# A change to a kernel

A Trainium2 kernel in raw Bass. Each change is traced through the code before it is run; then its result is given, and at the end why.

## The inputs

The reference program's inputs, by name, type and shape:

~~~text
x: float32 [10000, 512]
src: int32 [5000]
dst: int32 [5000]
edge_attr_64: float32 [5000, 64]
L0_gnn_W_e: float32 [64, 512]
L0_gnn_b_e: float32 [512]
L0_gnn_W1: float32 [512, 1024]
L0_gnn_b1: float32 [1024]
L0_gnn_g1: float32 [1024]
L0_gnn_beta1: float32 [1024]
L0_gnn_W2: float32 [1024, 512]
L0_gnn_b2: float32 [512]
L0_gnn_g2: float32 [512]
L0_gnn_beta2: float32 [512]
L0_gnn_eps: float32 []
L0_ffn_controller: float32 [512, 16, 4]
L0_ffn_f1: float32 [512, 16, 4, 32]
L0_ffn_f2: float32 [16, 4, 32, 512]
~~~

## The kernel

This version passes the check below. Parts that the changes do not touch are left out, as marked.

~~~python
import numpy as np
import concourse.bass as bass
from concourse import mybir
from contextlib import ExitStack
F32 = mybir.dt.float32
F32R = mybir.dt.float32r
I32 = mybir.dt.int32
ALU = mybir.AluOpType
ACT = mybir.ActivationFunctionType
AX = mybir.AxisListType
N, H = 10000, 512
E, ED = 5000, 64
P = 128
KH = H // P
# ... lines 15 to 19 left out
EU = 8
# ... lines 21 to 23 left out
NCH = N // CW
# ... lines 25 to 28 left out
ES = NE * NS
GB = P // GT
TB = 8
BW = TB * P
NB = -(-N // BW)
QB = ES // GT
UB = 3
def wait_apart(eng, met, *waits):
    found = [(sem, value if isinstance(value, int) else eng.to_reg(value)) for sem, value in waits]
    eng.wait_ge(*met)
    for sem, value in found:
        eng.wait_ge(sem, value)
def edge_aggregate(nc, sem, psum, ident, x, src, dst, edge_attr, W_e, b_e, agg, W1, w1):
    with ExitStack() as ctx:
# ... lines 43 to 46 left out
        before = sb("before", [P, P])
# ... lines 48 to 86 left out
        def tile_of(it, u):
            it, u = it + u // EU, u % EU
            rows = ER if isinstance(it, int) and it * EU + u == ET else P
            return it * EU + u, u, rows, it
        def turns(eng, turn):
            turn(0, False)
            with eng.Fori(1, TURNS - 2) as it:
# ... lines 94 to 96 left out
        def exists(it, u):
            return not isinstance(it, int) or it * EU + u <= ET
        def used(t, u, n):
            earlier = [v for v in range(EU) if v % n == u % n]
            back = n if u >= n else EU - max(earlier) + u
            return 0 if isinstance(t, int) and t < back else t - back + 1
        def all_zero(eng):
            for i in range(ZQ):
                eng.wait_ge(zeroed[i], 16 * len(pieces[i::ZQ]))
        def static0(value):
            return isinstance(value, int) and value == 0
        def load(eng, it, u):
            t, u, p, it = tile_of(it, u)
            if not (isinstance(it, int) and it == 0):
                wait_apart(eng, (const, CONST), (ix, t - EU + 1), (gat[u], it * 16), (tpr, t - EU + 1))
            e0 = t * P
            eng.dma_start(scol[u][0:p, :], src[bass.ds(e0, p)].rearrange("(p a) -> p a", a=1)).then_inc(ld[u], 16)
            eng.dma_start(dcol[u][0:p, :], dst[bass.ds(e0, p)].rearrange("(p a) -> p a", a=1)).then_inc(ld[u], 16)
            eng.dma_start(drow[u][0:p, 0:p], dst[bass.ds(e0, p)].rearrange("(a p) -> a p", a=1).to_broadcast([p, p])).then_inc(ld[u], 16)
            eng.dma_start(ea[u][0:p, :], edge_attr[bass.ds(e0, p), :]).then_inc(ld[u], 16)
        with nc.Block() as block:
            @block.sync
            def _(sp):
# ... lines 120 to 126 left out
                def turn(it, last):
                    for u in range(EU):
                        if exists(it, u + EU):
                            load(sp, it, u + EU)
                    if isinstance(it, int) and it == 0:
# ... lines 132 to 136 left out
            def _(act):
                def attributes(it, u):
                    t, u, p, it = tile_of(it, u)
                    act.wait_ge(tpr, t + 1)
                    if not (isinstance(it, int) and it == 0):
                        act.wait_ge(emr, t - EU + 1)
                    nc.scalar.activation(eaT[0:ED, u, 0:p], tp[u % 2][0:ED, 0:p], ACT.Copy).then_inc(etr, 1)
                def turn(it, last):
                    for u in range(EU):
                        t, _, p, _ = tile_of(it, u)
                        if exists(it, u + 1):
                            attributes(it, u + 1)
                        act.wait_ge(prr, t + 1)
                        if not (isinstance(it, int) and it == 0):
# ... lines 151 to 153 left out
                        if not (isinstance(it, int) and it == 0):
# ... lines 155 to 162 left out
            def _(pool):
# ... lines 164 to 168 left out
                nc.gpsimd.iota(trash[:, :], pattern=[[0, 1]], base=N, channel_multiplier=1,
# ... lines 170 to 175 left out
                def gather(it, u):
                    t, u, p, it = tile_of(it, u)
                    free = [] if isinstance(it, int) and it == 0 else [(xnr, t - EU + 1)]
                    wait_apart(pool, (const, CONST), (ld[u], (it + 1) * 64), *free)
# ... lines 180 to 186 left out
                def scatter(it, u):
                    t, u, p, it = tile_of(it, u)
                    earlier = [] if isinstance(t, int) and t == 0 else [(sca, t * 16)]
# ... lines 190 to 198 left out
                def turn(it, last):
                    for u in range(EU):
                        scatter(it, u)
                        if exists(it, u + EU):
                            gather(it, u + EU)
                        if exists(it, u + ROOTS):
# ... lines 205 to 207 left out
            def _(dve):
                dve.wait_ge(const, CONST)
                def tile(it, u):
                    t, u, p, it = tile_of(it, u)
                    first = isinstance(it, int) and it == 0
# ... lines 213 to 243 left out
                def turn(it, last):
                    for u in range(EU):
                        tile(it, u)
                    if isinstance(it, int) and it == TURNS - 2:
# ... lines 248 to 253 left out
            def _(pe):
# ... lines 255 to 269 left out
                def turn(it, last):
                    for u in range(EU):
                        if exists(it, u + 1):
# ... lines 273 to 290 left out
def gnn_up(nc, sem, psum, ident, mhalf, x, agg, w1, b1, eps, h1T, stats1, W2, w2):
    with ExitStack() as ctx:
# ... lines 293 to 318 left out
        def chunks(eng, body):
            body(1, 1)
            body(2, 0)
            with eng.Fori(1, (NCH - 2) // 2) as it:
                body(it * 2 + 1, 1)
                body(it * 2 + 2, 0)
            body(NCH - 1, 1)
        def static(c, least):
            return isinstance(c, int) and c < least
        with nc.Block() as block:
            @block.sync
            def _(sp):
# ... lines 331 to 348 left out
                with sp.Fori(0, (NCH - 4) // 2) as it:
# ... lines 350 to 360 left out
            def _(pool):
# ... lines 362 to 365 left out
                def body(c, b):
                    root(c, b)
                    if isinstance(c, int) and c <= 2:
                        half = range((c - 1) * KF // 2, c * KF // 2)
                        pool.wait_ge(w2ld, 16)
                        for k in half:
                            nc.gpsimd.tensor_copy(w2["hi"][:, k, :], w2["whole"][:, k, :]).then_inc(w2h, 1)
                        for k in half:
                            pool.wait_ge(w2h, k + 1)
                            nc.gpsimd.tensor_tensor(w2["lo"][:, k, :], w2["whole"][:, k, :],
                                                    w2["hi"][:, k, :].bitcast(F32), ALU.subtract).then_inc(w2l, 1)
                chunks(pool, body)
                pool.wait_ge(w2l, KF)
            @block.vector
            def _(dve):
# ... lines 381 to 383 left out
                def prepare(c, b):
                    if b == 0:
                        dve.wait_ge(ldx[0], (c // 2 + 1) * 32 if isinstance(c, int) else (c + 2) * 16)
# ... lines 387 to 419 left out
                def body(c, b):
                    prepare(c, b)
                    stats(c - 1, 1 - b, 0, 4)
                    low(c, b)
                    stats(c - 1, 1 - b, 4, KF)
                chunks(dve, body)
# ... lines 426 to 428 left out
            def _(act):
# ... lines 430 to 436 left out
                def evict(c, b, m0, m1):
                    if not static(c, 2) and m0 == 0:
                        if b == 0:
                            act.wait_ge(sto[0], (c // 2) * 16 if isinstance(c, int) else c * 8)
# ... lines 441 to 448 left out
                def body(c, b):
                    evict(c - 1, 1 - b, 0, 4)
                    high(c, b)
                    evict(c - 1, 1 - b, 4, KF)
                chunks(act, body)
                evict(NCH - 1, 1, 0, KF)
            @block.tensor
            def _(pe):
# ... lines 457 to 473 left out
                def body(c, b):
                    multiply(c - 1, 1 - b, 0, 4)
                    turn(c, b)
                    multiply(c - 1, 1 - b, 4, KF)
                chunks(pe, body)
# ... lines 479 to 491 left out
def gnn_down(nc, sem, psum, mhalf, h1T, g1, beta1, w2, b2, h2T, stats1, stats2):
    with ExitStack() as ctx:
# ... lines 494 to 512 left out
        def static(c, least):
            return isinstance(c, int) and c < least
        def chunks(eng, body):
            body(0, 0)
            body(1, 1)
            with eng.Fori(1, NCH // 2) as it:
                body(it * 2, 0)
                body(it * 2 + 1, 1)
        def half(c, b, of):
            return (c - b) * (of // 2) + of
        with nc.Block() as block:
            @block.sync
            def _(sp):
# ... lines 526 to 538 left out
                with sp.Fori(0, NCH // 2 - 1) as it:
# ... lines 540 to 552 left out
            def _(dve):
# ... lines 554 to 569 left out
                with dve.Fori(1, NCH // 2) as it:
# ... lines 571 to 577 left out
            def _(act):
# ... lines 579 to 602 left out
                with act.Fori(1, NCH // 2) as it:
# ... lines 604 to 617 left out
def mixture(nc, sem, psum, ident, mhalf, x, h2T, x1d, g2, beta2, controller, f1, f2, out, stats2):
    with ExitStack() as ctx:
# ... lines 620 to 623 left out
        cts = sb("controller_s", [P, KH, ES])
        yT = sb("yT", [P, KH, ES, TB * GB])
        ibd = sb("inner_bd", [P, NE, TB, NS, GB])
        pT = sb("perm_T", [ES, TB, P], F32R)
        pn = [sb(f"perm_new{i}", [ES, P], F32R) for i in range(2)]
        gc, bc = sb("g2c", [P, KH]), sb("beta2c", [P, KH])
        mv2, ve2, rs2 = sb("mv2", [P, KH, 2]), sb("ve2", [P, KH]), sb("rs2", [P, KH])
        sc, sh = sb("scale2", [P, KH]), sb("shift2", [P, KH])
        h2 = [sb(f"h2in{i}", [P, KH, 2 * P]) for i in range(2)]
        gT = sb("gT", [P, KH, 2 * P])
        x1 = [sb(f"x1_{i}", [P, H]) for i in range(2)]
        st, mv = sb("st2", [P, 6]), sb("mvx", [P, 2])
        ve, rs = sb("vex", [P, 1]), sb("rsx", [P, 1])
        xn = sb("xn2", [P, H])
        xhi = [sb(f"xn2_hi{i}", [P, H], F32R) for i in range(2)]
        xlo = [sb(f"xn2_lo{i}", [P, H], F32R) for i in range(2)]
        xT = sb("xn2_T", [P, KH, P])
        lg, mx = sb("logits", [ES, P]), sb("logits_max", [ES, GB])
        tie = sb("tie", [ES, GT])
        pbd = sb("perm_bd", [P, ES, GB], F32R)
        rbd = sb("back_bd", [P, QB, P], F32R)
        ihi = [sb(f"inter_hi{i}", [P, H], F32R) for i in range(UB)]
        ilo = [sb(f"inter_lo{i}", [P, H], F32R) for i in range(UB)]
        x1b = [sb(f"x1_back{i}", [P, H]) for i in range(2)]
        rep = sb("rep", [ES, QB * P], F32R)
        repf = x1b[0][0:ES, :]
        pidx, pq = sb("pidx", [P, 1], I32), sb("pq", [P, 2], I32)
        pqf = sb("pqf", [P, 2])
        gid, tgid = sb("gid", [P, GB]), x1b[1][:, 0:P]
        mtg, mrt = sb("mask_token_group", [P, GB]), sb("mask_row_token", [P, P])
        bA, bB, bD, bF = psum[0], psum[1], psum[3:5], psum[7]
        bI = [psum[2], psum[5], psum[6]]
        bL, bP = bB[0:ES, 0:P], bB[:, 0:ES]
        wld, wctl, wf1, wf2 = sem("norm2_loaded"), sem("controller_loaded"), sem("f1_loaded"), sem("f2_loaded")
        nrm = [sem(n) for n in ("h2_agg", "h2_var_eps", "h2_rstd", "scale2_ready", "mean_scaled2", "shift2_ready")]
        cst, cstv = sem("ffn_const"), sem("ffn_const_v")
        ldh = [sem(f"h2_loaded{i}") for i in range(2)]
        ldx = [sem(f"x_loaded{i}") for i in range(2)]
        x1s = [sem(f"x1_stored{i}") for i in range(2)]
        ldb = [sem(f"x1_back_loaded{i}") for i in range(2)]
        ots = [sem(f"out_stored{i}") for i in range(2)]
        gr, t1, x1r = sem("g_ready"), sem("g_transposed"), sem("x1_ready")
        bst, bag, vpe, rst = sem("x1_stats"), sem("x1_meanvar"), sem("x1_var_eps"), sem("x1_rstd")
        xnr, xhr, xlr, t2, xTr = sem("xn2_ready"), sem("xn2_hi_r"), sem("xn2_lo_r"), sem("xn2_transposed"), sem("xn2T_ready")
        pnr = sem("perm_new_ready")
        lgp, lgr, mxr, pTr = sem("logits_psum"), sem("logits_ready"), sem("max_ready"), sem("permT_ready")
        ptp, pbr, yp, yr = sem("perm_transposed"), sem("perm_bd_ready"), sem("y_psum"), sem("y_ready")
        inp, inv, ina = sem("inner_psum"), sem("inner_ready_v"), sem("inner_ready_a")
        rp, rr, ip, ihr, ilr = sem("r_psum"), sem("r_ready"), sem("inter_psum"), sem("inter_hi_r"), sem("inter_lo_r")
        fp, otr = sem("final_psum"), sem("out_ready")
# ... lines 674 to 720 stand in the diff
                      bD[h][32 * s:32 * s + 32, :].rearrange("p (e j g) -> p e j g", e=8, g=GB), *more)
        def unit_of(kb, u):
            return kb * UNITS + u
        def freed(kb, u):
            if u >= UB:
                return unit_of(kb, u - UB) + 1
            if static(kb, 1):
                return 0
            return (kb - 1) * UNITS + max(v for v in range(UNITS) if v % UB == u % UB) + 1
        with nc.Block() as block:
            @block.sync
            def _(sp):
                with nc.allow_non_contiguous_dma(reason="vectors by channel"):
                    sp.dma_start(gc[:, :], g2.rearrange("(m p) -> p m", p=P)).then_inc(wld, 16)
                    sp.dma_start(bc[:, :], beta2.rearrange("(m p) -> p m", p=P)).then_inc(wld, 16)
                    sp.dma_start(cts[:, :, :], controller.rearrange("(k p) e s -> p k (e s)", p=P)).then_inc(wctl, 16)
                def load_h(k, p):
                    pair = k * (TB // 2) + p
                    if not static(pair, 2):
                        sp.wait_ge(gr, (pair - 1) * KH)
                    sp.dma_start(h2[p % 2][:, :, :], h2T[:, :, bass.ds(row(k, 2 * p), 2 * P)].rearrange("m p n -> p m n"))\
                        .then_inc(ldh[p % 2], 16)
                def load_x(k, j):
                    t = k * TB + j
                    if not static(t, 2):
                        wait_apart(sp, (wld, 32), (xnr, t - 1), (x1s[j % 2], by2(t, j % 2, 16) - 16))
                    sp.dma_start(x1[j % 2][:, :], x[bass.ds(row(k, j), P), :]).then_inc(ldx[j % 2], 16)
                def store_x1(k, j):
                    t = k * TB + j
                    sp.wait_ge(x1r, t + 1)
                    sp.dma_start(x1d[bass.ds(t * P, P), :], x1[j % 2][:, :]).then_inc(x1s[j % 2], 16)
                def load_back(kb, j):
                    t = kb * TB + j
                    sp.wait_ge(x1s[j % 2], by2(t, j % 2, 16))
                    if not static(t, 2):
                        sp.wait_ge(ots[j % 2], by2(t, j % 2, 16) - 16)
                    sp.dma_start(x1b[j % 2][:, :], x1d[bass.ds(t * P, P), :]).then_inc(ldb[j % 2], 16)
                def store_out(kb, j):
                    t = kb * TB + j
# ... lines 760 to 771 stand in the diff
                        store_out(kb - 1, TB - 1)
# ... lines 773 to 784 stand in the diff
                        if what == "unit" and n % QB == 2 and n >= QB:
                            store_out(kb, n // QB - 1)
                    if k is None:
                        store_out(kb, TB - 1)
                blocks(sp, body)
                for b in range(2):
                    sp.wait_ge(ots[b], 16 * (TB // 2) * NB)
            @block.gpsimd
            def _(pool):
                nc.gpsimd.iota(pidx[:, :], pattern=[[0, 1]], base=0, channel_multiplier=1).then_inc(cst, 1)
                nc.gpsimd.iota(gid[:, :], pattern=[[1, GB]], base=0, channel_multiplier=0,
                               allow_small_or_imprecise_dtypes=True).then_inc(cst, 1)
                nc.gpsimd.iota(tgid[:, :], pattern=[[1, GB], [0, GT]], base=0, channel_multiplier=0,
                               allow_small_or_imprecise_dtypes=True).then_inc(cst, 1)
                pool.wait_ge(cst, 3)
                pool.wait_ge(cstv, 1)
                nc.gpsimd.affine_select(out=repf[:, :], in_=repf[:, :], compare_op=ALU.is_ge, fill=0.0, base=0,
                                        pattern=[[1, QB * P]], channel_multiplier=-GB).then_inc(cst, 1)
                pool.wait_ge(cst, 4)
                nc.gpsimd.affine_select(out=repf[:, :], in_=repf[:, :], compare_op=ALU.is_ge, fill=0.0, base=GB - 1,
                                        pattern=[[-1, QB * P]], channel_multiplier=GB).then_inc(cst, 1)
# ... lines 806 to 812 stand in the diff
                            nc.gpsimd.tensor_tensor(rs[:, :], ve[:, :], mhalf[:, 0:1], ALU.pow).then_inc(rst, 1)
                            free = [] if static(t, 2) else [(yp, (t - 1) * KH)]
                            wait_apart(pool, (cst, 5), (xnr, t + 1), *free)
                            nc.gpsimd.tensor_copy(xhi[n % 2][:, :], xn[:, :]).then_inc(xhr, 1)
                            pool.wait_ge(xhr, t + 1)
                            nc.gpsimd.tensor_tensor(xlo[n % 2][:, :], xn[:, :], xhi[n % 2][:, :].bitcast(F32),
                                                    ALU.subtract).then_inc(xlr, 1)
                        if what == "spread":
                            t = k * TB + n
                            free = [] if static(k, 1) else [(rp, t - TB + 1)]
                            wait_apart(pool, (cst, 5), (pnr, t + 1), *free)
                            nc.gpsimd.tensor_copy(pT[:, n, :], pn[n % 2][:, :].bitcast(F32)).then_inc(pTr, 1)
                blocks(pool, body)
            @block.vector
            def _(dve):
                nc.vector.memset(repf[:, :], 1.0).then_inc(cstv, 1)
                nc.vector.memset(ibd[:, :, :, :, :], 0.0).then_inc(cstv, 1)
                for t in range(GT):
                    nc.vector.memset(tie[:, t:t + 1], float(np.linspace(0.0, 1e-6, GT, dtype=np.float32)[t])).then_inc(cstv, 1)
                dve.wait_ge(wld, 32)
                norm_constants(nc, dve, None, gc, bc, stats2, mv2, ve2, rs2, sc, sh, nrm, KH, None)
                dve.wait_ge(cst, 5)
                nc.vector.tensor_copy(rep[:, :], repf[:, :]).then_inc(cstv, 1)
                nc.vector.tensor_scalar(pq[:, 0:1], pidx[:, :], 4, None, ALU.logical_shift_right).then_inc(cstv, 1)
                nc.vector.tensor_scalar(pq[:, 1:2], pidx[:, :], GB - 1, None, ALU.bitwise_and).then_inc(cstv, 1)
                dve.wait_ge(cstv, GT + 5)
                nc.vector.tensor_copy(pqf[:, :], pq[:, :]).then_inc(cstv, 1)
                dve.wait_ge(cstv, GT + 6)
                nc.vector.tensor_scalar(mtg[:, :], gid[:, :], pqf[:, 0:1], None, ALU.is_equal).then_inc(cstv, 1)
                nc.vector.tensor_scalar(mrt[:, :], tgid[:, :], pqf[:, 1:2], None, ALU.is_equal).then_inc(cstv, 1)
                dve.wait_ge(cstv, GT + 8)
                def new_tile(k, j):
                    t = k * TB + j
                    dve.wait_ge(t1, t + 1)
                    dve.wait_ge(ldx[j % 2], by2(t, j % 2, 16))
                    nc.vector.tensor_tensor(x1[j % 2][:, :], x1[j % 2][:, :], bA[:, :], ALU.add).then_inc(x1r, 1)
                    dve.wait_ge(x1r, t + 1)
                    nc.vector.bn_stats(st[:, :], x1[j % 2][:, :]).then_inc(bst, 1)
                    wait_apart(dve, (cstv, GT + 8), (bst, t + 1))
                    nc.vector.bn_aggr(mv[:, :], st[:, :]).then_inc(bag, 1)
                    dve.wait_ge(bag, t + 1)
                    nc.vector.tensor_scalar_add(ve[:, :], mv[:, 1:2], EPS).then_inc(vpe, 1)
                def normalize(k, j):
                    t = k * TB + j
                    dve.wait_ge(rst, t + 1)
                    if not static(t, 1):
                        dve.wait_ge(t2, t)
                        dve.wait_ge(xlr, t)
                    nc.vector.tensor_scalar(xn[:, :], x1[j % 2][:, :], mv[:, 0:1], rs[:, 0:1],
                                            ALU.subtract, ALU.mult).then_inc(xnr, 1)
                def select(k, j):
                    t = k * TB + j
                    dve.wait_ge(lgp, t + 1)
                    lg3 = lg[:, :].rearrange("p (g t) -> p g t", t=GT)
                    nc.vector.tensor_tensor(lg3, bL.rearrange("p (g t) -> p g t", t=GT),
                                            tie[:, :].unsqueeze(1).to_broadcast([ES, GB, GT]), ALU.add).then_inc(lgr, 1)
                    dve.wait_ge(lgr, t + 1)
                    nc.vector.tensor_reduce(mx[:, :], lg3, AX.X, ALU.max).then_inc(mxr, 1)
                    dve.wait_ge(mxr, t + 1)
                    if not static(t, 2):
                        dve.wait_ge(pTr, t - 1)
                        dve.wait_ge(ptp, t - 1)
                    nc.vector.tensor_tensor(pn[j % 2][:, :].rearrange("p (g t) -> p g t", t=GT), lg3,
                                            mx[:, :].unsqueeze(2).to_broadcast([ES, GB, GT]), ALU.is_equal).then_inc(pnr, 1)
                def spread(k, j):
                    t = k * TB + j
                    dve.wait_ge(ptp, t + 1)
                    if not static(t, 1):
                        dve.wait_ge(yp, t * KH)
                    nc.vector.tensor_tensor(pbd[:, :, :], bP.unsqueeze(2).to_broadcast([P, ES, GB]),
                                            mtg[:, :].unsqueeze(1).to_broadcast([P, ES, GB]), ALU.mult).then_inc(pbr, 1)
                def back_rows(kb, j):
                    t = kb * TB + j
                    dve.wait_ge(rp, t + 1)
                    if not static(t, 1):
                        dve.wait_ge(fp, t * QB)
                    nc.vector.tensor_tensor(rbd[:, :, :], bA[:, :].rearrange("p (b t) -> p b t", t=P),
                                            mrt[:, :].unsqueeze(1).to_broadcast([P, QB, P]), ALU.mult).then_inc(rr, 1)
                def inter_low(kb, u):
                    q = unit_of(kb, u)
                    dve.wait_ge(ihr, q + 1)
                    if not static(freed(kb, u), 1):
                        dve.wait_ge(fp, freed(kb, u))
                    nc.vector.tensor_tensor(ilo[u % UB][:, :], bI[u % UB][:, :], ihi[u % UB][:, :].bitcast(F32),
                                            ALU.subtract).then_inc(ilr, 1)
                def result(kb, j):
                    t = kb * TB + j
                    dve.wait_ge(fp, (t + 1) * QB)
# ... lines 901 to 914 stand in the diff
                        if what == "unit":
                            inter_low(kb, n)
                            if n % QB == 1:
                                if n >= QB:
                                    result(kb, n // QB - 1)
                                back_rows(kb, n // QB)
                        if what == "inner":
                            dve.wait_ge(inp, k * 2 + n + 1)
                            for s in range(0, NS, 2):
                                relu(nc.vector.tensor_scalar_max, n, s, 0.0).then_inc(inv, 1)
                        if what == "ends":
                            result(kb, TB - 1)
                blocks(dve, body)
            @block.scalar
            def _(act):
                act.wait_ge(nrm[5], 1)
                def nonlinear(k, p):
                    pair = k * (TB // 2) + p
                    act.wait_ge(ldh[p % 2], by2(pair, p % 2, 16))
                    if not static(pair, 1):
                        act.wait_ge(t1, pair * 2)
                    for c in range(KH):
                        nc.scalar.activation(gT[:, c, :], h2[p % 2][:, c, :], ACT.Silu, bias=sh[:, c:c + 1],
                                             scale=sc[:, c:c + 1]).then_inc(gr, 1)
                def to_yT(k, j, c):
                    t = k * TB + j
                    act.wait_ge(yp, t * KH + c + 1)
# ... lines 942 to 950 stand in the diff
                            to_yT(k, n, 0)
                            to_yT(k, n, 1)
                        if what == "sum_b":
                            to_yT(k, n, 2)
                            to_yT(k, n, 3)
                        if what == "unit":
                            q = unit_of(kb, n)
                            act.wait_ge(ip, q + 1)
                            if not static(freed(kb, n), 1):
                                act.wait_ge(fp, freed(kb, n))
                            nc.scalar.activation(ihi[n % UB][:, :], bI[n % UB][:, :], ACT.Copy).then_inc(ihr, 1)
                        if what == "turn_x":
                            t = k * TB + n
                            act.wait_ge(t2, t + 1)
                            if not static(t, 1):
# ... lines 966 to 972 stand in the diff
                            for s in range(1, NS, 2):
                                relu(nc.scalar.activation, n, s, ACT.Relu).then_inc(ina, 1)
                blocks(act, body)
            @block.tensor
            def _(pe):
                pe.wait_ge(cstv, GT + 8)
                def turn_g(k, kb, j, rowed):
                    t = k * TB + j
                    pe.wait_ge(gr, (k * (TB // 2) + j // 2 + 1) * KH)
                    if not static(t, 1):
                        pe.wait_ge(x1r, t)
                    if kb is not None and not (static(kb, 1) and rowed == 0):
                        pe.wait_ge(rr, kb * TB + rowed)
                    for c in range(KH):
                        last = nc.tensor.transpose(bA[:, c * P:(c + 1) * P],
                                                   gT[:, c, (j % 2) * P:(j % 2 + 1) * P], ident[:, :])
                    last.then_inc(t1, 1)
                def turn_x(k, j):
                    t = k * TB + j
# ... lines 992 to 999 stand in the diff
                def logits(k, j):
                    t = k * TB + j
                    pe.wait_ge(xTr, t + 1)
                    if static(t, 1):
                        pe.wait_ge(wctl, 16)
                    else:
                        pe.wait_ge(pbr, t)
                    for c in range(KH):
                        last = nc.tensor.matmul(bL, cts[:, c, :], xT[:, c, :], start=(c == 0), stop=(c == KH - 1))
# ... lines 1009 to 1015 stand in the diff
                    t = k * TB + j
                    if chunks[0] == 0:
                        pe.wait_ge(pbr, t + 1)
                        pe.wait_ge(xlr, t + 1)
                        if j == 0 and not static(k, 1):
                            pe.wait_ge(inv, k * NS)
                            pe.wait_ge(ina, k * NS)
                    for c in chunks:
                        q = t * KH + c
                        if not static(q, 2):
                            pe.wait_ge(yr, q - 1)
                        o = bD[c % 2][:, :]
                        r = pbd[:, :, :].rearrange("p e g -> p (e g)")
                        nc.tensor.matmul(o, xhi[j % 2][:, c * P:(c + 1) * P], r, start=True, stop=False)
                        nc.tensor.matmul(o, xlo[j % 2][:, c * P:(c + 1) * P], r, start=False, stop=True).then_inc(yp, 1)
                def rows(k, kb, j, turned):
                    if k is not None:
                        pe.wait_ge(x1r, k * TB + turned)
                    if not static(kb * TB + j, 1):
                        pe.wait_ge(rr, kb * TB + j)
                    pe.wait_ge(pTr, kb * TB + j + 1)
                    for b in range(QB):
                        last = nc.tensor.matmul(bA[:, b * P:(b + 1) * P], rep[:, b * P:(b + 1) * P], pT[:, j, :],
                                                start=True, stop=True)
                    last.then_inc(rp, 1)
                def inter(kb, u):
                    j, b, q = u // QB, u % QB, unit_of(kb, u)
                    if static(kb, 1) and u == 0:
                        pe.wait_ge(wf2, 16)
                    if j == 0 and b % 2 == 0:
                        pe.wait_ge(inv, kb * NS + b + 2)
                        pe.wait_ge(ina, kb * NS + b + 2)
                    if not static(freed(kb, u), 1):
                        pe.wait_ge(ilr, freed(kb, u))
                    for i in range(NS):
                        e = 4 * b + i
                        last = nc.tensor.matmul(bI[u % UB][32 * i:32 * i + 32, :],
                                                ibd[:, e, j, :, :].rearrange("p s g -> p (s g)"), f2s[:, e, :],
                                                start=True, stop=True)
                    last.then_inc(ip, 1)
                def final(kb, u):
                    j, b, q = u // QB, u % QB, unit_of(kb, u)
                    if b == 0:
                        pe.wait_ge(rr, kb * TB + j + 1)
                        if not static(kb * TB + j, 1):
                            pe.wait_ge(otr, kb * TB + j)
                    pe.wait_ge(ilr, q + 1)
                    nc.tensor.matmul(bF[:, :], rbd[:, b, :], ihi[u % UB][:, :], start=(b == 0), stop=False)
                    nc.tensor.matmul(bF[:, :], rbd[:, b, :], ilo[u % UB][:, :], start=False, stop=(b == QB - 1))\
                        .then_inc(fp, 1)
                def inner(k, h):
                    if static(k, 1):
                        pe.wait_ge(wf1, 16)
                    if h == 0:
                        pe.wait_ge(yr, (k + 1) * TB * KH)
                    for e in range(8 * h, 8 * h + 8):
                        for c in range(KH):
                            for s in range(NS):
                                es = e * NS + s
                                last = nc.tensor.matmul(
                                    bD[h][32 * s:32 * s + 32, (e % 8) * 64:(e % 8) * 64 + 64],
                                    f1s[:, c, es * FF:(es + 1) * FF], yT[:, c, es, :],
# ... lines 1078 to 1085 stand in the diff
                        if what == "select":
                            logits(k, n)
                        if what == "sum_a":
                            sums(k, n, (0, 1))
                        if what == "sum_b":
                            sums(k, n, (2, 3))
                        if what == "turn_x":
                            turn_x(k, n)
                        if what == "spread":
                            turn_p(k, n)
                        if what == "unit":
                            inter(kb, n)
                            if n % QB == 1:
                                rows(k, kb, n // QB, turned)
                                rowed += 1
                            if n >= 2:
                                final(kb, n - 2)
                        if what == "ends":
                            final(kb, n - 2)
                            final(kb, n - 1)
                        if what == "inner":
                            inner(k, n)
                blocks(pe, body)
def gnn_mixture(nc, x, src, dst, edge_attr, W_e, b_e, W1, b1, g1, beta1, W2, b2, g2, beta2, eps,
                controller, f1, f2, out):
    agg = nc.dram_tensor("aggregate", [N + TRASH, H], F32, kind="Internal").ap()
    h1T = nc.dram_tensor("h1T", [KF, P, N], F32, kind="Internal").ap()
    h2T = nc.dram_tensor("h2T", [KH, P, N], F32, kind="Internal").ap()
    x1d = nc.dram_tensor("x1", [NB * BW, H], F32, kind="Internal").ap()
    with ExitStack() as ctx:
        psum = [ctx.enter_context(nc.psum_tensor(f"bank{i}", [P, 512], F32)) for i in range(8)]
        ident = ctx.enter_context(nc.sbuf_tensor("ident", [P, P], F32))
        mhalf = ctx.enter_context(nc.sbuf_tensor("mhalf", [P, KF], F32))
        stats2 = ctx.enter_context(nc.sbuf_tensor("stats2", [P, KH, NCH * 6], F32))
        def sem(name):
            return ctx.enter_context(nc.semaphore(name))
        identity = sem("identity_ready")
        with nc.Block() as block:
            @block.gpsimd
            def _(pool):
                nc.gpsimd.memset(ident[:, :], 0.0).then_inc(identity, 1)
                pool.wait_ge(identity, 1)
                nc.gpsimd.affine_select(out=ident[:, :], in_=ident[:, :], compare_op=ALU.not_equal, fill=1.0,
                                        base=0, pattern=[[-1, P]], channel_multiplier=1).then_inc(identity, 1)
                pool.wait_ge(identity, 2)
                nc.gpsimd.memset(mhalf[:, :], -0.5).then_inc(identity, 1)
                pool.wait_ge(identity, 3)
            @block.tensor
            def _(pe):
                pe.wait_ge(identity, 3)
# ... lines 1136 to 1152 left out
def kernel(**inputs):
# ... lines 1154 to 1163 left out
    args.append(nc.dram_tensor("out_0", (N, H), F32, kind="ExternalOutput").ap())
# ... lines 1165 to 1167 left out
~~~

## The check

Each version is built for the chip and then run in the instruction-level simulator with its race detector on. The run must end, and the outputs must be finite and agree with the reference within bounds. A version can fail by a data race, a semaphore race, a deadlock, NaN or inf, wrong values, a read of memory that it has not written, or a refusal by the build. The simulator fills memory that was never written with NaN and refuses most reads of bytes that still belong to an earlier tile.

## Change 1, to the kernel above

~~~diff
--- before.py
+++ after.py
@@ -674,47 +674,56 @@
         def static(c, least):
             return isinstance(c, int) and c < least
         def row(k, j):
-            return (N - BW if isinstance(k, int) and k == NB - 1 else k * BW) + j * P
+            if isinstance(k, int) and k * TB + j >= (NB - 1) * TB:
+                return N - BW + (k - (NB - 1)) * BW + j * P
+            return k * BW + j * P
         def by2(t, par, of):
             return (t - par) * (of // 2) + of
         def blocks(eng, body):
             body(0, None)
             body(1, 0)
-            with eng.Fori(2, NB - 1) as k:
+            with eng.Fori(2, NB - 2) as k:
                 body(k, k - 1)
+            body(NB - 2, NB - 3)
             body(NB - 1, NB - 2)
             body(None, NB - 1)
-        STEPS = TB + 2
+        STEPS = TB + 1
         UNITS = TB * QB
+        def exists(k, j):
+            return k is not None and not (isinstance(k, int) and k == NB - 1 and j >= TB)
         def schedule(front, back):
+            if front is not None and static(front, 1):
+                yield "turn_g", 0
+                yield "turn_x", 0
             given = 0
             for m in range(STEPS):
                 goal = UNITS * (m + 1) // STEPS
-                units = list(range(given, goal)) if back else []
+                units = list(range(given, goal)) if back is not None else []
                 given = goal
-                if front and m < TB:
-                    yield "turn_g", m
-                if front and 1 <= m <= TB:
-                    yield "select", m - 1
-                if front and m >= 2:
-                    yield "sum_a", m - 2
+                new = m < TB and exists(front, m + 1)
+                if new:
+                    yield "turn_g", m + 1
+                if front is not None and m < TB:
+                    yield "select", m
+                if front is not None and m >= 1:
+                    yield "sum_a", m - 1
                 for u in units[:1]:
                     yield "unit", u
-                if front and m < TB:
-                    yield "turn_x", m
-                if front and m >= 2:
-                    yield "sum_b", m - 2
+                if new:
+                    yield "turn_x", m + 1
+                if front is not None and m >= 1:
+                    yield "sum_b", m - 1
                 for u in units[1:2]:
                     yield "unit", u
-                if front and 1 <= m <= TB:
-                    yield "spread", m - 1
+                if front is not None and m < TB:
+                    yield "spread", m
                 for u in units[2:]:
                     yield "unit", u
-            if front:
+            if front is not None:
                 yield "inner", 0
-            if back:
+            if back is not None:
                 yield "ends", UNITS
-            if front:
+            if front is not None:
                 yield "inner", 1
         def relu(op, h, s, *more):
             return op(ibd[32 * s:32 * s + 32, 8 * h:8 * h + 8, :, s, :],
@@ -760,12 +769,11 @@
                     sp.wait_ge(otr, t + 1)
                     sp.dma_start(out[bass.ds(row(kb, j), P), :], x1b[j % 2][:, :]).then_inc(ots[j % 2], 16)
                 def body(k, kb):
-                    if k is not None:
+                    if static(k, 1):
                         load_h(k, 0)
                         load_x(k, 0)
                         load_x(k, 1)
                         load_h(k, 1)
-                    if static(k, 1):
                         sp.dma_start(f1s[:, :, :], f1.rearrange("(k p) e s f -> p k (e s f)", p=P)).then_inc(wf1, 16)
                         sp.dma_start(f2s[:, :, :], f2.rearrange("e s f d -> (s f) e d")).then_inc(wf2, 16)
                     if kb is not None and not static(kb, 1):
@@ -773,12 +781,12 @@
                     if k is None:
                         for b in range(2):
                             sp.wait_ge(ots[b], 16 * (TB // 2) * (NB - 1))
-                    for what, n in schedule(k is not None, kb is not None):
+                    for what, n in schedule(k, kb):
                         if what == "turn_g":
                             store_x1(k, n)
-                            if 1 <= n and n + 1 < TB:
+                            if n >= 1 and exists(k, n + 1):
                                 load_x(k, n + 1)
-                            if n % 2 and n // 2 + 2 < TB // 2:
+                            if n % 2 and exists(k, n + 3):
                                 load_h(k, n // 2 + 2)
                         if what == "unit" and n % QB == 1:
                             load_back(kb, n // QB)
@@ -806,7 +814,7 @@
                 pool.wait_ge(nrm[1], 1)
                 nc.gpsimd.tensor_tensor(rs2[:, :], ve2[:, :], mhalf[:, 0:KH], ALU.pow).then_inc(nrm[2], 1)
                 def body(k, kb):
-                    for what, n in schedule(k is not None, kb is not None):
+                    for what, n in schedule(k, kb):
                         if what == "turn_g":
                             t = k * TB + n
                             pool.wait_ge(vpe, t + 1)
@@ -901,14 +909,14 @@
                     dve.wait_ge(ldb[j % 2], by2(t, j % 2, 16))
                     nc.vector.tensor_tensor(x1b[j % 2][:, :], bF[:, :], x1b[j % 2][:, :], ALU.add).then_inc(otr, 1)
                 def body(k, kb):
-                    for what, n in schedule(k is not None, kb is not None):
+                    for what, n in schedule(k, kb):
                         if what == "turn_g":
                             new_tile(k, n)
                             if n == 0:
                                 normalize(k, n)
                         if what == "select":
                             select(k, n)
-                            if n + 1 < TB:
+                            if exists(k, n + 1):
                                 normalize(k, n + 1)
                         if what == "spread":
                             spread(k, n)
@@ -942,9 +950,9 @@
                     nc.scalar.activation(yT[:, c, :, j * GB:(j + 1) * GB],
                                          bD[c % 2][:, :].rearrange("p (e g) -> p e g", g=GB), ACT.Copy).then_inc(yr, 1)
                 def body(k, kb):
-                    if k is not None:
+                    if static(k, 1):
                         nonlinear(k, 0)
-                    for what, n in schedule(k is not None, kb is not None):
+                    for what, n in schedule(k, kb):
                         if what == "sum_a":
                             if n == 0 and not static(k, 1):
                                 act.wait_ge(inp, k * 2)
@@ -966,7 +974,7 @@
                                 act.wait_ge(lgp, t)
                             nc.scalar.activation(xT[:, :, :], bB[:, :].rearrange("p (k n) -> p k n", n=P),
                                                  ACT.Copy).then_inc(xTr, 1)
-                            if n % 2 and n + 1 < TB:
+                            if n % 2 and exists(k, n + 1):
                                 nonlinear(k, n // 2 + 1)
                         if what == "inner":
                             act.wait_ge(inp, k * 2 + n + 1)
@@ -992,8 +1000,6 @@
                     pe.wait_ge(xnr, t + 1)
                     if not static(t, 1):
                         pe.wait_ge(lgr, t)
-                        if j == 0:
-                            pe.wait_ge(pbr, t)
                     for c in range(KH):
                         last = nc.tensor.transpose(bB[:, c * P:(c + 1) * P], xn[:, c * P:(c + 1) * P], ident[:, :])
                     last.then_inc(t2, 1)
@@ -1009,7 +1015,7 @@
                     last.then_inc(lgp, 1)
                 def turn_p(k, j):
                     t = k * TB + j
-                    turned = t + 2 if j + 1 < TB else t + 1
+                    turned = t + 2 if exists(k, j + 1) else t + 1
                     wait_apart(pe, (cstv, GT + 8), (pnr, t + 1), (xTr, turned))
                     nc.tensor.transpose(bP, pn[j % 2][:, :].bitcast(F32), ident[0:ES, 0:ES]).then_inc(ptp, 1)
                 def sums(k, j, chunks):
@@ -1078,8 +1084,8 @@
                                     start=(c == 0), stop=(c == KH - 1))
                     last.then_inc(inp, 1)
                 def body(k, kb):
-                    turned, rowed = 0, 0
-                    for what, n in schedule(k is not None, kb is not None):
+                    turned, rowed = (0 if static(k, 1) else 1), 0
+                    for what, n in schedule(k, kb):
                         if what == "turn_g":
                             turn_g(k, kb, n, rowed)
                             turned += 1
~~~

### Trace

1. Hunks, in order.
 - Hunk 1: `row` extends past the block end. `blocks` peels `NB - 2`. `STEPS` goes from 10 to 9. `schedule` runs `turn_g`/`turn_x` one tile ahead, into tile 8 of block k, which is tile 0 of k+1.
 - Hunks 2-3 (sync): head loads only in block 0; `load_x`/`load_h` guarded by `exists`. Touches `x1`, `h2`, `ldx`, `ldh`, `x1s`.
 - Hunk 4 (gpsimd): only the `schedule` call.
 - Hunk 5 (vector): `normalize(k, n + 1)` under `exists`.
 - Hunks 6-7 (scalar): `nonlinear` moved likewise; `gT`, `gr`.
 - Hunk 8: the `pbr` wait leaves `turn_x`; bank `bB`.
 - Hunk 9: `turned` in `turn_p`.
 - Hunk 10: PE `turned` starts at 1.

2. Constants. NB = ceil(10000/1024) = 10 and TB = 8. The shift by 4 in `pq` against `gid` gives GT = 16, so GB = 8. `relu` covers 16 experts and four 32-row strips, so ES = 64, QB = 4, UNITS = 32.

3. `row`: is tile 8 of block 8 placed at block 9's start? 8*8+8 = 72 >= 72 gives 10000-1024-1024+1024 = 8976, equal to `row(9, 0)`. The loop registers end at 7, and row(7, 8) = 8192, block 8's start. Peeling NB-2 is what makes this come out right.

4. Loads. `load_x` at turn_g n brings n+1: n=7 brings tile 8, n=8 brings tile 9, and the next block's n=1 brings its tile 2. No tile is skipped or doubled. `load_h` at n=1,3,5,7 brings pairs 2,3,4,5, the last two being the next block's 0 and 1. `(gr, (pair - 1) * KH)` protects the buffer of pair-2. In block 9 `exists(9, 8)` stops all of them.

5. `nonlinear(k, n // 2 + 1)` at turn_x 7 handles pair 4, in step 6; `turn_g(k, 8)` in step 7 waits `gr` for it. `gT` is reused after `t1 >= pair * 2`, which turn_g 7 of step 6 meets. Closed.

6. Does dropping `pbr` expose `bP` in `bB`? Tile 8's `turn_x` now follows `logits(k, 7)`, which itself waits `pe.wait_ge(pbr, t)`, covering the read of the previous perm transpose. `lgr` covers `bL`. `turn_p(k, 7)` then waits `xTr >= t + 2`, so ACT has read tile 8's transposes before `bP` is overwritten. Closed for memory.

7. `bA`: block k starts with tile 0 already turned, so `turned` = 1 is right, and `rows` waits `x1r >= k*8 + turned`. At step m that is m+2 tiles, all issued. Closed.

8. Units per step: goals 32*(m+1)//9 = 3, 7, 10, 14, 17, 21, 24, 28, 32. Steps hold units 0-2, 3-6, 7-9, 10-13, 14-16, 17-20, 21-23, 24-27, 28-31. `rows` for tile j runs at unit 4j+1: units 1 and 5 in steps 0 and 1, 9 and 13 in steps 2 and 3, 17 in step 5, 21 in step 6, 25 in step 7, 29 in step 8.

9. Pool's `spread` for tile n now sits in step n and carries `free = [] if static(k, 1) else [(rp, t - TB + 1)]`: `pT[:, n, :]` may not be overwritten until `rows(kb, n)` has run. From n=4, `rows` comes a step later than the spread that waits for it. Can Pool's later work be needed before that `rows`?

10. n=4: Pool stops at spread 4 in step 4 with turn_g 6 behind it. PE's unit 17 is the first unit of step 5, after turn_g 6, logits 5 and sum_a 4 but before turn_x 6. `rows` needs `x1r` (new_tile 6, which DVE does before `normalize(6)`), `rr` from back_rows 3 in step 3, and the preceding `inter` needs `ilr` of unit 14, from step 4. None needs Pool's turn_g 6. It closes, with a stall. n=5 has the same form: unit 21 is first in step 6, ahead of turn_x 7.

11. n=6 differs. Unit 25 is the second unit of step 7, emitted by `for u in units[1:2]`, after `yield "turn_x", m + 1` and sum_b. Unit 24, first in the step, runs no `rows` since 24 % 4 = 0. With k=1, kb=0:
 - Pool, step 6, spread 6: t = 14, waits `rp >= 7`, the seventh `rows` of block 0, at unit 25. Six have run by then.
 - Pool, step 7, turn_g 8: t = 16, would issue the `ALU.pow` raising `rst` to 17. It is behind the blocked spread on the same queue.
 - DVE, step 7: new_tile 8 and select 7, then `normalize(1, 8)` does `dve.wait_ge(rst, t + 1)` with 17.
 - PE, step 7: turn_g 8, logits 7, sum_a 6, unit 24, then turn_x 8: `pe.wait_ge(xnr, t + 1)` with 17, which that normalize raises. Unit 25 is behind it.

12. Is there a way out? `rp` is raised only in `rows`, `rst` only in Pool's turn_g, `xnr` only in `normalize`. `exists(1, 8)` is True, so turn_x 8 is emitted. The waits are on separate queues, each held in order, and the Trainium skill has engines meeting only through semaphores. The cycle is Pool on `rp`, PE on `xnr`, DVE on `rst`, back to Pool. It does not depend on timing.

13. Check against the former plan: with ten steps unit 25 fell in step 8 and spread 6 in step 7, but no turn_g or turn_x was emitted in step 8, so PE reached unit 25 without Pool's help. The look-ahead to tile 8 makes the new edge.

14. Block 0 has no units and no `rp` wait, so it runs through. Nothing in steps 3 to 7 shows a race before block 1's step 7. The forecast is a certain stop there: three engines waiting on one another, before the outputs can be compared.

Verdict before the run: it deadlocks (chance of passing: 3 in 100).

### Result

The version deadlocked.

~~~text
DeadlockException: Deadlock detected!
simulate(): machine quiescent with 7 timeline(s) still parked — deadlock:
  Core 0: PE waits for DVE, DVE waits for PL, PL waits for PE.
  The program has branches, so an instruction said to be still to come may never run.
  Core 0: PE is stuck at I-10968 (EventSemaphore, just before kernel.py:1004): xn2_ready (Sem211) is 16 and must be >= 17. DVE I-7171 (TensorScalarPtr, kernel.py:869) would add 1, but comes 1 instruction after I-7170, where DVE is stuck; 23 more instructions would add to it.
  Core 0: DVE is stuck at I-7170 (EventSemaphore, just before kernel.py:869): x1_rstd (Sem210) is 16 and must be >= 17. PL I-6270 (TensorTensor, kernel.py:821) would add 1, but comes 1 instruction after I-6268, where PL is stuck; 23 more instructions would add to it.
  Core 0: PL is stuck at I-6268 (TensorCopy, kernel.py:832): r_psum (Sem228) is 6 and must be >= 7. PE I-10990 (Matmult, kernel.py:1044) would add 1, but comes 17 instructions after I-10968, where PE is stuck; 33 more instructions would add to it.
  Core 0: ACT is stuck at I-8900 (EventSemaphore, just before kernel.py:975): xn2_transposed (Sem214) is 16 and must be >= 17. PE I-10972 (Matmult, kernel.py:1004) would add 1, but comes 4 instructions after I-10968, where PE is stuck; 23 more instructions would add to it.
  Core 0: SP is stuck at I-5454 (DMACopy, kernel.py:770): out_ready (Sem234) is 5 and must be >= 6. DVE I-7180 (TensorTensor, kernel.py:910) would add 1, but comes 7 instructions after I-7170, where DVE is stuck; 34 more instructions would add to it.
~~~

## Trying a fix

Step 11 found it: PE needs `xn2_ready` 17 (16 held), DVE `x1_rstd` 17 (16), PL `r_psum` 7 (6). Unit 25 must precede `turn_x` 8. Rounding `goal` up puts it first in step 7, keeping both the look-ahead and `STEPS` at 9.

~~~diff
--- before.py
+++ after.py
@@ -698,5 +698,5 @@
             given = 0
             for m in range(STEPS):
-                goal = UNITS * (m + 1) // STEPS
+                goal = -(-UNITS * (m + 1) // STEPS)
                 units = list(range(given, goal)) if back is not None else []
                 given = goal
~~~

Goals become 4, 8, 11, 15, 18, 22, 25, 29, 32. Units 13, 17 and 21 end steps 3, 4 and 5; units 25 and 29 lead steps 7 and 8. PE reaches `rows` for tile 6 needing only work issued before Pool's blocked spread, plus `new_tile` 8, which needs no Pool work. All 32 units remain before `ends`. The risk is a race in the look-ahead across blocks that the deadlock hid; the printed waits appear to cover it. Chance of passing: 87 in 100.

The patched version passed the check.

The pass confirms the new unit order and shows no race or wrong value behind the stop; nothing was run on a chip. The patch cures the cycle without a new wait, keeping the look-ahead and nine steps; it relies on unit 25 standing ahead of `turn_x` 8, here first in step 7. Two wordings fail: "Units 13, 17 and 21 end steps 3, 4 and 5", since unit 14 ends step 3; and "must precede", since breaking any one edge of the cycle suffices.

## Why change 1 failed

The rule comes from the code's queue order: a wait may name a later entry of the schedule only if the increment it waits for can be reached, through every engine that increment depends on, without the work queued behind the wait. Before the change, Pool's same lines were safe because no turn_g or turn_x stood between tile 6's spread and its `rows`. A chip would hang too, though not run there: the Trainium skill's page "Debugging Trainium Hangs" lists unsatisfiable semaphore waits as a cause.

The trace in hindsight. The forecast was right, and steps 11 and 12 decided it: their `rp >= 7`, `rst` 17 and `xnr` 17 match the message exactly, as does "Six have run by then". Step 13's account of the ten-step plan recounts correctly.

Step 7 is false in a detail: "At step m that is m+2 tiles". That holds for steps 0 to 7 of a block that looks ahead; step 8 emits no turn_g, so unit 29's `rows` waits on 9 tiles, not 10. Block 9 likewise stops at 8 in step 7. The conclusion that the tiles are issued stands. Step 4 is also wrong in a detail: in block 9, `load_h` for pair 5 is stopped by `exists(9, 10)`, not by `exists(9, 8)`; its conclusion stands too.

The first run supports step 10, since it got past tiles 4 and 5. The patched version's pass bears out the conclusions of steps 3 to 7 for later blocks too, in the simulator and with units in the new order.

To carry over. When a schedule is regrouped so that one engine's work for a later tile moves ahead, check for each wait that guards a buffer's reuse whether the work queued behind it is needed, through other engines, before the increment it waits for; count the step of each unit for every tile, since here tiles 4 and 5 passed and tile 6 did not.
